# Softmax stage rebalanced between ScalarE and VectorE: denominator inverse as Ln/Exp on ScalarE, probability rounding on VectorE, step order revised

A Trainium2 kernel in raw Bass, reviewed for correctness before it was run.

## The reference

~~~python
import numpy as np
import jax
import jax.numpy as jnp
def _softmax(x, axis=-1):
    return jax.nn.softmax(x, axis=axis)
def _gelu(x):
    return jax.nn.gelu(x, approximate=True)
def _silu(x):
    return jax.nn.silu(x)
def _sigmoid(x):
    return jax.nn.sigmoid(x)
def _layernorm(x, axis=-1, eps=1e-05):
    m = jnp.mean(x, axis=axis, keepdims=True)
    v = jnp.var(x, axis=axis, keepdims=True)
    return (x - m) / jnp.sqrt(v + eps)
def _scatter_add(tgt, idx, src, axis=0):
    return tgt.at[idx].add(src)
def _segment_sum(src, seg, n):
    return jax.ops.segment_sum(src, seg, n)
kernel_name = 'mk_adaln_d1_jaxref_r8_f73b33'
def setup_inputs(seed: int=0):
    np.random.seed(seed)
    _w = jnp.asarray
    def _L0_attn_setup():
        import jax, jax.numpy as jnp
        import numpy as np
        HEADS = 16
        DIM_HEAD = 128
        SCALE = 16.0
        EPS = 1e-05
        def _layernorm(x, g):
            mu = jnp.mean(x, axis=-1, keepdims=True)
            var = jnp.mean((x - mu) ** 2, axis=-1, keepdims=True)
            return (x - mu) * jax.lax.rsqrt(var + EPS) * g
        def _l2norm(t):
            return t * jax.lax.rsqrt(jnp.sum(t * t, axis=-1, keepdims=True) + 1e-12)
        key = jax.random.key(seed)
        ks = jax.random.split(key, 5)
        B, N, dim = (2, 256, 256)
        hidden = HEADS * DIM_HEAD
        x = jax.random.normal(ks[0], (B, N, dim), dtype=jnp.float32)
        g_norm = jnp.ones((dim,), dtype=jnp.float32)
        Wq = jax.random.normal(ks[1], (dim, hidden), dtype=jnp.float32) * dim ** (-0.5)
        Wkv = jax.random.normal(ks[2], (dim, 2 * DIM_HEAD), dtype=jnp.float32) * dim ** (-0.5)
        Wout = jax.random.normal(ks[3], (hidden, dim), dtype=jnp.float32) * hidden ** (-0.5)
        g_out = jnp.ones((dim,), dtype=jnp.float32)
        return {'x': x, 'g_norm': g_norm, 'Wq': Wq, 'Wkv': Wkv, 'Wout': Wout, 'g_out': g_out}
    _L0_attn_in = _L0_attn_setup()
    def _L0_ffn_setup():
        import jax, jax.numpy as jnp
        import numpy as np
        DIM = 256
        N_EXPERTS = 8
        TOP_K = 2
        key = jax.random.key(seed)
        ks = jax.random.split(key, 5)
        x = jax.random.normal(ks[0], (4, 512, DIM), dtype=jnp.float32)
        W_up = jax.random.normal(ks[1], (DIM, DIM), dtype=jnp.float32) * (1.0 / np.sqrt(DIM))
        W_down = jax.random.normal(ks[2], (DIM, DIM), dtype=jnp.float32) * (1.0 / np.sqrt(DIM))
        W_gate = jax.random.normal(ks[3], (N_EXPERTS, DIM), dtype=jnp.float32) * (1.0 / np.sqrt(DIM))
        W_expert = jax.random.normal(ks[4], (DIM, DIM), dtype=jnp.float32) * (1.0 / np.sqrt(DIM))
        return {'x': x, 'W_up': W_up, 'W_down': W_down, 'W_gate': W_gate, 'W_expert': W_expert}
    _L0_ffn_in = _L0_ffn_setup()
    _L0_c = _w((lambda *s: np.random.randn(*s).astype(np.float32) * 0.05)(16, 256))
    _L0_wmod = _w((lambda *s: np.random.randn(*s).astype(np.float32) * 0.05)(256, 6 * 256) * 256 ** (-0.5))
    _d = {'L0_attn_x': _L0_attn_in['x'], 'L0_attn_g_norm': _L0_attn_in['g_norm'], 'L0_attn_Wq': _L0_attn_in['Wq'], 'L0_attn_Wkv': _L0_attn_in['Wkv'], 'L0_attn_Wout': _L0_attn_in['Wout'], 'L0_attn_g_out': _L0_attn_in['g_out'], 'L0_ffn_W_up': _L0_ffn_in['W_up'], 'L0_ffn_W_down': _L0_ffn_in['W_down'], 'L0_ffn_W_gate': _L0_ffn_in['W_gate'], 'L0_ffn_W_expert': _L0_ffn_in['W_expert'], 'L0_c': _L0_c, 'L0_wmod': _L0_wmod}
    _x0 = _d['L0_attn_x']
    _d['L0_attn_x'] = jax.random.normal(jax.random.fold_in(jax.random.key(seed), 1), (16, 256, 256), dtype=_x0.dtype)
    del _x0
    return _d
def reference(L0_attn_x, L0_attn_g_norm, L0_attn_Wq, L0_attn_Wkv, L0_attn_Wout, L0_attn_g_out, L0_ffn_W_up, L0_ffn_W_down, L0_ffn_W_gate, L0_ffn_W_expert, L0_c, L0_wmod):
    def _L0_attn_ref(x, g_norm, Wq, Wkv, Wout, g_out):
        import jax, jax.numpy as jnp
        import numpy as np
        HEADS = 16
        DIM_HEAD = 128
        SCALE = 16.0
        EPS = 1e-05
        def _layernorm(x, g):
            mu = jnp.mean(x, axis=-1, keepdims=True)
            var = jnp.mean((x - mu) ** 2, axis=-1, keepdims=True)
            return (x - mu) * jax.lax.rsqrt(var + EPS) * g
        def _l2norm(t):
            return t * jax.lax.rsqrt(jnp.sum(t * t, axis=-1, keepdims=True) + 1e-12)
        B, N, dim = x.shape
        xn = _layernorm(x, g_norm)
        q = xn @ Wq
        kv = xn @ Wkv
        k, v = (kv[..., :DIM_HEAD], kv[..., DIM_HEAD:])
        q = q.reshape(B, N, HEADS, DIM_HEAD).transpose(0, 2, 1, 3)
        q = q * SCALE
        q = _l2norm(q)
        k = _l2norm(k)
        s = jnp.sqrt(SCALE).astype(x.dtype)
        q = q * s
        k = k * s
        sim = jnp.einsum('bhid,bjd->bhij', q, k)
        attn = jax.nn.softmax(sim.astype(jnp.float32), axis=-1).astype(sim.dtype)
        out = jnp.einsum('bhij,bjd->bhid', attn, v)
        out = out.transpose(0, 2, 1, 3).reshape(B, N, HEADS * DIM_HEAD)
        out = out @ Wout
        return _layernorm(out, g_out)
    def _L0_ffn_ref(x, W_up, W_down, W_gate, W_expert):
        import jax, jax.numpy as jnp
        import numpy as np
        DIM = 256
        N_EXPERTS = 8
        TOP_K = 2
        logits = jnp.einsum('bsd,ed->bse', x, W_gate)
        routing_weights, selected_experts = jax.lax.top_k(logits, TOP_K)
        shared_out = jnp.einsum('bsd,od->bso', jax.nn.relu(jnp.einsum('bsd,od->bso', x, W_up)), W_down)
        rw = jax.nn.softmax(routing_weights, axis=-1)
        expert_out = jnp.einsum('bsd,do->bso', x, W_expert)
        moe_out = jnp.sum(rw, axis=-1, keepdims=True) * expert_out
        return shared_out + moe_out
    x = L0_attn_x
    mod = (_silu(L0_c) @ L0_wmod).reshape(L0_c.shape[0], 6, 1, -1)
    sa, ca, ga, sb, cb, gb = (mod[:, 0], mod[:, 1], mod[:, 2], mod[:, 3], mod[:, 4], mod[:, 5])
    ga = (2 * (ga >= 0) - 1) * jnp.maximum(jnp.abs(ga), 0.25)
    gb = (2 * (gb >= 0) - 1) * jnp.maximum(jnp.abs(gb), 0.25)
    h = _layernorm(x, axis=-1) * (1 + ca) + sa
    x = x + ga * _L0_attn_ref(h, L0_attn_g_norm, L0_attn_Wq, L0_attn_Wkv, L0_attn_Wout, L0_attn_g_out)
    h = _layernorm(x, axis=-1) * (1 + cb) + sb
    x = x + gb * _L0_ffn_ref(h, L0_ffn_W_up, L0_ffn_W_down, L0_ffn_W_gate, L0_ffn_W_expert)
    return x
_drawn_inputs = setup_inputs
def setup_inputs(seed=0):
    import zlib
    import numpy as np
    out = dict(_drawn_inputs(seed))
    spreads = {'L0_attn_g_norm': (1.0, 0.2), 'L0_attn_g_out': (1.0, 0.2)}
    factors = {}
    for name, (base, spread) in spreads.items():
        noise = np.random.default_rng([zlib.crc32(name.encode()), seed]).standard_normal(out[name].shape)
        drawn = base * np.exp(spread * noise) if base else spread * noise
        out[name] = jnp.asarray(drawn.astype(out[name].dtype))
    for name, factor in factors.items():
        out[name] = (out[name] * factor).astype(out[name].dtype)
    return out
~~~

## The kernel before

This version passed the check below.

Parts that the change does not touch are left out, as marked.

~~~python
from contextlib import ExitStack
import concourse.bass as bass
from concourse import mybir
F32 = mybir.dt.float32
F32R = mybir.dt.float32r
ALU = mybir.AluOpType
ACT = mybir.ActivationFunctionType
B, N, D = 16, 256, 256
HEADS, DH = 16, 128
P = 128
DC = D // P
PAIRS = B // 2
TOK = 2 * N
KT = N // P
TILES = TOK // P
EXPERTS = 8
EG = D + EXPERTS
LN_EPS = 1e-5
SCALE = 16.0
L2_EPS = 1e-12
ONE = 1.0 / SCALE
LN_OPS = 3 * TILES + 4
E_MOD = 12
MOD_FIX = 13
GATE = 4 + 5
def adaln_block(nc, x, g_norm_pc, wq, wkv, wo, g_out, wup_t, wdown_t, wgate_t, wexp, c_t, wmod, scratch, out):
# ... lines 27 to 29 left out
    with ExitStack() as ctx:
        def sb(name, shape, dt=F32):
            return ctx.enter_context(nc.sbuf_tensor(name, shape, dt))
        def psum(name, shape):
            return ctx.enter_context(nc.psum_tensor(name, shape, F32))
        def sem(name):
            return ctx.enter_context(nc.semaphore(name))
        ps_q = psum("ps_q", [P, TOK])
        ps_s = psum("ps_s", [P, TOK])
        ps_sim = psum("ps_sim", [P, KT, TOK])
        ps_o = psum("ps_o", [P, TOK])
        ps_out = psum("ps_out", [P, TILES, D])
        ps_x = psum("ps_x", [P, TOK])
# ... lines 43 to 73 left out
        q_h, q_l = sb("q_h", [P, TOK], F32R), sb("q_l", [P, TOK], F32R)
        pr = sb("pr", [P, KT, TOK])
        pr_h, pr_l = sb("pr_h", [P, 2, KT, TOK], F32R), sb("pr_l", [P, 2, KT, TOK], F32R)
        ss = sb("ss", [P, TOK])
        ss_h, ss_l = sb("ss_h", [P, TOK], F32R), sb("ss_l", [P, TOK], F32R)
        o_work = sb("o_work", [P, 2, TOK])
        rden, on = o_work[:, 0, :], o_work[:, 1, :]
        o_h, o_l = sb("o_h", [P, 2, TOK], F32R), sb("o_l", [P, 2, TOK], F32R)
        ln_p = (sb("st_p", [P, TILES, 6]), sb("mv_p", [P, TILES, 2]), sb("y0_p", [P, TILES]), sb("nf_p", [P, TILES]), sb("rs_p", [P, TILES]))
# ... lines 83 to 88 left out
        gout16 = sq[0:B, 0:D]
        mod_rows = (pr[0:B, :, :].rearrange("b c (k d) -> b (c k) d", d=D),
                    q_work[0:B, 0, :].rearrange("b (k d) -> b k d", d=D))
        c_in, gn_in, gout_in = sem("c_in"), sem("gn_in"), sem("gout_in")
        wmod_in = [sem(f"wmod_in{n}") for n in range(3)]
        wkv_in, w2_in = sem("wkv_in"), sem("w2_in")
        stage_in = [sem("stage_in0"), sem("stage_in1")]
        xin_in, moda_in, xres_in, modb_in = sem("xin_in"), sem("moda_in"), sem("xres_in"), sem("modb_in")
        out_stored, mod_stored = sem("out_stored"), sem("mod_stored")
        const_zero, const_done, ones_done, eps_done = sem("const_zero"), sem("const_done"), sem("ones_done"), sem("eps_done")
        w_hi, w_lo = sem("w_hi"), sem("w_lo")
        wkv_hi, wkv_lo = sem("wkv_hi"), sem("wkv_lo")
        w2_hi, w2_lo = sem("w2_hi"), sem("w2_lo")
        c_exp, c_chain, mod_mm, mod_fix = sem("c_exp"), sem("c_chain"), sem("mod_mm"), sem("mod_fix")
        p_ln, p_mod, p_rs = sem("p_ln"), sem("p_mod"), sem("p_rs")
        xt_tr, xnh_done, xnl_done = sem("xt_tr"), sem("xnh_done"), sem("xnl_done")
        xch_done, xcl_done = sem("xch_done"), sem("xcl_done")
        kproj_done, ksq_done, ksqh_done, ksql_done = sem("kproj_done"), sem("ksq_done"), sem("ksqh_done"), sem("ksql_done")
        ksum_done, kln_done, rk_done, kn_done, kh_done, kl_done = sem("ksum_done"), sem("kln_done"), sem("rk_done"), sem("kn_done"), sem("kh_done"), sem("kl_done")
        vproj_done, vt_done, vtr_done, vh_done, vl_done = sem("vproj_done"), sem("vt_done"), sem("vtr_done"), sem("vh_done"), sem("vl_done")
        qproj_done, sq_done, sqh_done, sql_done = sem("qproj_done"), sem("sq_done"), sem("sqh_done"), sem("sql_done")
        qsum_done, qln_done, rq_done, qn_done, qh_done, ql_done = sem("qsum_done"), sem("qln_done"), sem("rq_done"), sem("qn_done"), sem("qh_done"), sem("ql_done")
        sim_done, exp_done, ph_done, pl_done = sem("sim_done"), sem("exp_done"), sem("ph_done"), sem("pl_done")
        ss_done, ssh_done, ssl_done, den_done = sem("ss_done"), sem("ssh_done"), sem("ssl_done"), sem("den_done")
        av_done, rden_done, on_done, oh_done, ol_done = sem("av_done"), sem("rden_done"), sem("on_done"), sem("oh_done"), sem("ol_done")
        out_done = sem("out_done")
        oxa_done, oxd_done, e_ln, e_mod, e_rs = sem("oxa_done"), sem("oxd_done"), sem("e_ln"), sem("e_mod"), sem("e_rs")
        h_tr, hh_done, hl_done = sem("h_tr"), sem("hh_done"), sem("hl_done")
        up_done, rh_done, rl_done = sem("up_done"), sem("rh_done"), sem("rl_done")
        xg_done, ex_done, gate, gate_exp = sem("xg_done"), sem("ex_done"), sem("gate"), sem("gate_exp")
        shared_done, f_done = sem("shared_done"), sem("f_done")
        def after(eng, s, value):
            if isinstance(value, int) and value <= 0:
                return
            eng.wait_ge(s, value)
        class Step:
            def __init__(self, t, t16, h, first, last, past=False):
                self.t, self.t16, self.h, self.first, self.last, self.past = t, t16, h, first, last, past
            def n(self, d, per=1, k=None):
                k = per if k is None else k
                base = self.t16 if per == 1 else self.t * (HEADS * per)
                return base + (per * (self.h + d) + k)
            def has(self, d):
                if self.past:
                    return d < 0
                return not (self.first and self.h + d < 0) and not (self.last and self.h + d >= HEADS)
        def run(eng, step):
            for h in range(HEADS):
# ... lines 137 to 143 left out
        END = [Step(PAIRS, PAIRS * HEADS, h, False, True, past=True) for h in range(2)]
        START = [Step(0, 0, h, False, False) for h in (-2, -1)]
        block = ctx.enter_context(nc.Block())
        @block.sync
        def _(sp):
# ... lines 149 to 153 left out
            def load_late(w):
                after(sp, e_mod, w * E_MOD)
                sp.dma_start(mod_b, mod_v[w, :, 2:6, :].partition_broadcast(P)).then_inc(modb_in, 16)
                sp.dma_start(xres, x_v[w]).then_inc(xres_in, 16)
# ... lines 158 to 162 left out
            wmod_v = wmod.rearrange("(c p) n -> p c n", p=P)
            for n, place in enumerate((pr, q_work, o_work)):
                sp.dma_start(place[:, :, :], wmod_v[:, :, n * 512:(n + 1) * 512]).then_inc(wmod_in[n], 16)
            sp.dma_start(gout16, g_out.partition_broadcast(B)).then_inc(gout_in, 16)
# ... lines 167 to 179 left out
            for i, w in enumerate((None, wup_t, wdown_t)):
                after(sp, w2_lo, i)
                if w is None:
                    place = stage2[:, 0:DC * EG].rearrange("p (c n) -> p c n", c=DC)
# ... lines 184 to 200 left out
        def _(pe):
            def mm3(o, wh, wl, mh, ml, start, stop, **kw):
                pe.matmul(o, wh, mh, start=start, stop=False, **kw)
                pe.matmul(o, wh, ml, start=False, stop=False, **kw)
                return pe.matmul(o, wl, mh, start=False, stop=stop, **kw)
            def project(o, wh, wl, cols, xh, xl):
                for c in range(DC):
                    last = mm3(o, wh[:, c, cols], wl[:, c, cols], xh[:, c, :], xl[:, c, :], c == 0, c == DC - 1)
                return last
            def column_sums(hi, lo):
                pe.matmul(ps_s[:, :], ones[:, :], hi, start=True, stop=False)
                return pe.matmul(ps_s[:, :], ones[:, :], lo, start=False, stop=True)
            def scores(s):
                pe.wait_ge(ql_done, s.n(0))
                if s.h == 0:
                    pe.wait_ge(kl_done, s.t + 1)
                for c in range(KT):
                    after(pe, exp_done, s.n(-1, KT, c + 1))
                    for b in range(2):
                        kt = slice((b * KT + c) * P, (b * KT + c + 1) * P)
                        tok = slice(b * N, (b + 1) * N)
                        last = mm3(ps_sim[:, c, tok], k_h[:, kt], k_l[:, kt], q_h[:, tok], q_l[:, tok], True, True)
                    last.then_inc(sim_done, 1)
            def q_norm(s):
                pe.wait_ge(sql_done, s.n(1))
                after(pe, rden_done, s.n(-2))
                if s.h == HEADS - 1 and not s.last:
                    pe.wait_ge(kln_done, s.t + 2)
                column_sums(sq_h[:, :], sq_l[:, :]).then_inc(qsum_done, 1)
            def attend(s):
                pe.wait_ge(pl_done, s.n(-1, KT))
                after(pe, on_done, s.n(-2))
                if s.h == 1:
                    pe.wait_ge(vl_done, s.t + 1)
                par = (s.h - 1) % 2
                for b in range(2):
                    tok = slice(b * N, (b + 1) * N)
                    for c in range(KT):
                        i = b * KT + c
                        last = mm3(ps_o[:, tok], v_h[:, i, :], v_l[:, i, :], pr_h[:, par, c, tok], pr_l[:, par, c, tok],
                                   c == 0, c == KT - 1)
                last.then_inc(av_done, 1)
            def softmax_sums(s):
                pe.wait_ge(ssl_done, s.n(-1))
                if s.has(1):
                    pe.wait_ge(qln_done, s.n(1))
                column_sums(ss_h[:, :], ss_l[:, :]).then_inc(den_done, 1)
            def q_project(s):
                after(pe, qn_done, s.n(1))
                if s.h + 2 == HEADS:
                    pe.wait_ge(xch_done, s.t + 2)
# ... lines 252 to 254 left out
            def out_project(s):
                pe.wait_ge(ol_done, s.n(-2))
                if s.h == 2:
                    after(pe, oxa_done, s.t)
                    after(pe, oxd_done, s.t)
                    if s.first:
                        pe.wait_ge(w_lo, 4)
                h, par = (s.h - 2) % HEADS, s.h % 2
                for j in range(TILES):
                    tile = slice(j * P, (j + 1) * P)
                    last = mm3(ps_out[:, j, :], o_h[:, par, tile], o_l[:, par, tile], wo_h[:, h, :], wo_l[:, h, :],
                               h == 0 and j % 2 == 0, h == HEADS - 1, skip_group_check=True)
                last.then_inc(out_done, 1)
            def x_transpose(u, c):
                if c == 0:
                    pe.wait_ge(p_ln, u * (2 * LN_OPS) + 2 * LN_OPS)
                else:
                    pe.wait_ge(xnl_done, u * DC + c)
                for i in range(TILES):
                    last = pe.transpose(ps_x[:, i * P:(i + 1) * P], xin[:, i // KT, i % KT, c * P:(c + 1) * P], ident[:, :])
                last.then_inc(xt_tr, 1)
            def k_project(u):
                pe.wait_ge(xnl_done, u * DC + DC)
                project(ps_x[:, :], wkv_h, wkv_l, slice(0, DH), xn_h, xn_l).then_inc(kproj_done, 1)
            def k_norm(u, s):
                pe.wait_ge(ksql_done, u + 1)
                if s is not None:
                    after(pe, rden_done, s.n(-1))
                column_sums(ksq_h[:, :], ksq_l[:, :]).then_inc(ksum_done, 1)
            def v_project(u):
                pe.wait_ge(kn_done, u + 1)
                project(ps_x[:, :], wkv_h, wkv_l, slice(DH, 2 * DH), xn_h, xn_l).then_inc(vproj_done, 1)
            def v_transpose(u):
                pe.wait_ge(vt_done, u + 1)
                for i in range(TILES):
                    last = pe.transpose(ps_x[:, i * P:(i + 1) * P], vt[:, i * P:(i + 1) * P], ident[:, :])
                last.then_inc(vtr_done, 1)
            def h_transpose(w, c):
                if c == 0:
                    pe.wait_ge(e_mod, w * E_MOD + 8)
                    if isinstance(w, int) and w == PAIRS - 1:
                        pe.wait_ge(f_done, w * TILES)
                    else:
                        pe.wait_ge(vl_done, w + 2)
                else:
                    pe.wait_ge(hl_done, w * DC + c)
                for i in range(TILES):
                    last = pe.transpose(ps_x[:, i * P:(i + 1) * P], ox[:, i // KT, i % KT, c * P:(c + 1) * P], ident[:, :])
                last.then_inc(h_tr, 1)
            def up(w, m):
                if m == 0:
# ... lines 306 to 374 left out
            def step(s):
                scores(s)
                if s.has(1):
                    q_norm(s)
                piece_a(s)
                if s.has(-1):
                    attend(s)
                    softmax_sums(s)
                if s.has(2):
                    q_project(s)
                if s.has(-2):
                    out_project(s)
                piece_b(s)
            pe.wait_ge(c_chain, 3)
            for n, (place, bank) in enumerate(((pr, ps_sim[:, 0, :]), (q_work, ps_sim[:, 1, :]), (o_work, ps_o[:, :]))):
                pe.wait_ge(wmod_in[n], 16)
                for c in range(DC):
# ... lines 392 to 409 left out
            run(pe, step)
            attend(END[0])
            softmax_sums(END[0])
            out_project(END[0])
            out_project(END[1])
            w = PAIRS - 1
            h_transpose(w, 0)
            h_transpose(w, 1)
            up(w, 0)
            up(w, 1)
            for j in range(TILES):
                expert(w, j)
            shared(w, 0)
            shared(w, 1)
        @block.scalar
        def _(act):
            def copy(o, i, **kw):
                return act.activation(o, i, ACT.Copy, **kw)
            def exps(s):
                for c in range(KT):
                    act.wait_ge(sim_done, s.n(0, KT, c + 1))
                    after(act, pl_done, s.n(-1, KT, c + 1))
                    if c == 0:
                        after(act, ss_done, s.n(-1))
                    act.activation(pr[:, c, :], ps_sim[:, c, :], ACT.Exp).then_inc(exp_done, 1)
            def p_hi(s):
                after(act, av_done, s.n(-2))
                for c in range(KT):
                    act.wait_ge(exp_done, s.n(0, KT, c + 1))
                    copy(pr_h[:, s.h % 2, c, :], pr[:, c, :]).then_inc(ph_done, 1)
            def rsqrt(o, i, eps, ln_sem, done_sem, count):
                act.activation(o, i, ACT.Ln, bias=eps[:, :]).then_inc(ln_sem, 1)
                act.wait_ge(ln_sem, count)
                act.activation(o, o, ACT.Exp, scale=-0.5).then_inc(done_sem, 1)
            def q_rsqrt(s):
                act.wait_ge(qsum_done, s.n(1))
                after(act, qn_done, s.n(0))
                rsqrt(rq, ps_s[:, :], eps_q, qln_done, rq_done, s.n(1))
            def o_hi(s):
                act.wait_ge(on_done, s.n(-1))
                after(act, out_done, s.n(-3))
                copy(o_h[:, (s.h - 1) % 2, :], on).then_inc(oh_done, 1)
            def squares(s):
                act.wait_ge(qproj_done, s.n(2))
                after(act, sql_done, s.n(1))
                act.activation(sq[:, :], ps_q[:, :], ACT.Square).then_inc(sq_done, 1)
                after(act, qsum_done, s.n(1))
                act.activation(sq_h[:, :], ps_q[:, :], ACT.Square).then_inc(sqh_done, 1)
            def xn_hi(u, c):
                act.wait_ge(xt_tr, u * DC + c + 1)
                if c == 0:
                    after(act, vproj_done, u)
                    after(act, xcl_done, u)
                copy(xn_h[:, c, :], ps_x[:, :], scale=gn[:, c:c + 1]).then_inc(xnh_done, 1)
            def x_move(u, s):
                if s is not None:
                    act.wait_ge(qproj_done, s.n(2))
                act.wait_ge(xnh_done, u * DC + DC)
                copy(xc_h[:, :, :], xn_h[:, :, :].bitcast(F32)).then_inc(xch_done, 1)
            def k_squares(u):
                act.wait_ge(kproj_done, u + 1)
                act.activation(ksq, ps_x[:, :], ACT.Square).then_inc(ksq_done, 1)
                act.activation(ksq_h[:, :], ps_x[:, :], ACT.Square).then_inc(ksqh_done, 1)
            def k_rsqrt(u):
                act.wait_ge(ksum_done, u + 1)
                act.wait_ge(ksql_done, u + 1)
                rsqrt(kr, ps_s[:, :], eps_k, kln_done, rk_done, u + 1)
            def ln_rsqrt(ln, ln_sem, ln_count, ln_chain, count):
                _, mv, y0, _, _ = ln
                act.wait_ge(ln_sem, ln_count)
                act.activation(y0[:, :], mv[:, :, 1], ACT.Ln, bias=eps_ln[:, :]).then_inc(ln_chain, 1)
                act.wait_ge(ln_chain, count + 1)
                act.activation(y0[:, :], y0[:, :], ACT.Exp, scale=-0.5).then_inc(ln_chain, 1)
            def p_rsqrt(u, k):
                ln_rsqrt(ln_p, p_ln, u * (2 * LN_OPS) + (k * LN_OPS + 2 * TILES), p_rs, u * 4 + 2 * k)
            def e_rsqrt(w, k):
                ln_rsqrt(ln_e, e_ln, w * (2 * LN_OPS) + (k * LN_OPS + 2 * TILES), e_rs, w * 4 + 2 * k)
            def k_hi(u, s):
                act.wait_ge(kn_done, u + 1)
                if s is not None:
                    act.wait_ge(sim_done, s.n(0, KT))
                copy(k_h[:, :], kn).then_inc(kh_done, 1)
            def v_copy(u):
                act.wait_ge(vproj_done, u + 1)
                act.wait_ge(kn_done, u + 1)
                copy(vt, ps_x[:, :]).then_inc(vt_done, 1)
            def v_hi(u, s):
                act.wait_ge(vtr_done, u + 1)
                if s is not None:
                    after(act, av_done, s.n(-1))
                copy(v_h[:, :, :].rearrange("p i d -> p (i d)"), ps_x[:, :]).then_inc(vh_done, 1)
            def take_out(w, s):
                act.wait_ge(out_done, s.n(-2))
                after(act, out_stored, w * 16)
                copy(ox[:, 0, :, :], ps_out[:, 0:KT, :]).then_inc(oxa_done, 1)
            def h_hi(w, c):
                act.wait_ge(h_tr, w * DC + c + 1)
                if c == 0:
                    after(act, xg_done, w * TILES)
                copy(ht_h[:, c, :], ps_x[:, :]).then_inc(hh_done, 1)
            def relu_hi(w, m):
                act.wait_ge(up_done, w * DC + m + 1)
                if m == 0:
                    after(act, shared_done, w * 2)
                act.activation(rt_h[:, m, :], ps_x[:, :], ACT.Relu).then_inc(rh_done, 1)
            def take_expert(w, j):
                act.wait_ge(xg_done, w * TILES + j + 1)
                if j == 0:
                    after(act, f_done, w * TILES)
                copy(ex[:, j, :], ps_x[:, 0:EG]).then_inc(ex_done, 1)
            def gate_exps(w):
                act.wait_ge(gate, w * GATE + 5)
                act.activation(g_e[:, :, :], g_d[:, :, :], ACT.Exp).then_inc(gate_exp, 1)
            def consume_a(s):
                h, t = s.h, s.t
# ... lines 525 to 553 left out
                        relu_hi(t - 1, 1)
                    if h == 9:
                        take_expert(t - 1, 1)
                    if h == 10:
                        take_expert(t - 1, 3)
                    if h == 11:
                        gate_exps(t - 1)
                if not s.last:
                    if h == 6:
                        p_rsqrt(t + 1, 0)
                    if h == 10:
                        p_rsqrt(t + 1, 1)
                    if h == 12:
                        xn_hi(t + 1, 0)
                    if h == 13:
                        x_move(t + 1, s)
                        k_squares(t + 1)
                    if h == 14:
                        k_rsqrt(t + 1)
            def step(s):
                exps(s)
                if s.has(1):
                    q_rsqrt(s)
                p_hi(s)
                consume_a(s)
                if s.has(-1):
                    o_hi(s)
                if s.has(2):
                    squares(s)
                consume_b(s)
            act.wait_ge(c_in, 16)
            act.activation(c_e[:, :, :], c_sb[:, :, :], ACT.Exp, scale=-1.0).then_inc(c_exp, 1)
            act.wait_ge(eps_done, 3)
            p_rsqrt(0, 0)
            act.wait_ge(wkv_in, 16)
            copy(wkv_h[:, :, :], ss[:, :].rearrange("p (c n) -> p c n", c=DC)).then_inc(wkv_hi, 1)
            act.wait_ge(stage_in[0], 16)
            copy(wq_h[:, 0, :], late[:, 0, :]).then_inc(w_hi, 1)
            act.wait_ge(stage_in[1], 16)
            copy(wq_h[:, 1, :], late[:, 1, :]).then_inc(w_hi, 1)
            p_rsqrt(0, 1)
            act.wait_ge(gn_in, 16)
            xn_hi(0, 0)
            xn_hi(0, 1)
            x_move(0, None)
            k_squares(0)
            k_rsqrt(0)
            v_copy(0)
            k_hi(0, None)
            v_hi(0, None)
            for i in range(2):
                act.wait_ge(stage_in[i], 32)
                copy(wo_h[:, 8 * i:8 * (i + 1), :], late[:, i, :].rearrange("p (h n) -> p h n", n=D)).then_inc(w_hi, 1)
                if i == 1:
                    q_rsqrt(START[1])
                squares(START[i])
            run(act, step)
            o_hi(END[0])
            take_out(PAIRS - 1, END[1])
            e_rsqrt(PAIRS - 1, 0)
            e_rsqrt(PAIRS - 1, 1)
            for c in range(DC):
                h_hi(PAIRS - 1, c)
            for m in range(DC):
                relu_hi(PAIRS - 1, m)
            for j in range(TILES):
                take_expert(PAIRS - 1, j)
            gate_exps(PAIRS - 1)
        @block.vector
        def _(dve):
            def sub(o, a, b):
                return dve.tensor_tensor(o, a, b, ALU.subtract)
            def ln_stats(src, ln, s, base):
                st, mv, _, nf, _ = ln
                for i in range(TILES):
                    dve.bn_stats(st[:, i, :], src[:, i // KT, i % KT, :]).then_inc(s, 1)
                dve.wait_ge(s, base + TILES)
                dve.memset(nf[:, :], 0.0)
                for i in range(TILES):
                    dve.bn_aggr(mv[:, i, :], st[:, i, :]).then_inc(s, 1)
            def ln_apply(src, dst, ln, s, base, guess, guess_count):
                _, mv, y0, nf, rs = ln
                dve.wait_ge(guess, guess_count)
                k = base + 2 * TILES
                dve.scalar_tensor_tensor(nf[:, :], mv[:, :, 1], LN_EPS, y0[:, :], ALU.add, ALU.mult).then_inc(s, 1)
                dve.wait_ge(s, k + 1)
                dve.tensor_tensor(nf[:, :], nf[:, :], y0[:, :], ALU.mult).then_inc(s, 1)
                dve.wait_ge(s, k + 2)
                dve.tensor_scalar(nf[:, :], nf[:, :], -0.5, 1.5, ALU.mult, ALU.add).then_inc(s, 1)
                dve.wait_ge(s, k + 3)
                dve.tensor_tensor(rs[:, :], nf[:, :], y0[:, :], ALU.mult).then_inc(s, 1)
                dve.wait_ge(s, k + 4)
                for i in range(TILES):
                    dve.tensor_scalar(dst[:, i // KT, i % KT, :], src[:, i // KT, i % KT, :], mv[:, i, 0:1], rs[:, i:i + 1],
                                      ALU.subtract, ALU.mult).then_inc(s, 1)
            def q_norms(s):
                dve.wait_ge(rq_done, s.n(1))
                dve.tensor_tensor(qn, ps_q[:, :], rq, ALU.mult).then_inc(qn_done, 1)
                dve.wait_ge(qn_done, s.n(1))
                after(dve, sim_done, s.n(0, KT))
                dve.tensor_copy(q_h[:, :], qn).then_inc(qh_done, 1)
            def ss_hi(s):
                dve.wait_ge(ss_done, s.n(0))
                after(dve, den_done, s.n(-1))
                dve.tensor_copy(ss_h[:, :], ss[:, :]).then_inc(ssh_done, 1)
            def q_lo(s):
                dve.wait_ge(qh_done, s.n(1))
                sub(q_l[:, :], qn, q_h[:, :].bitcast(F32)).then_inc(ql_done, 1)
            def p_lo(s, c):
                dve.wait_ge(ph_done, s.n(0, KT, c + 1))
                sub(pr_l[:, s.h % 2, c, :], pr[:, c, :], pr_h[:, s.h % 2, c, :].bitcast(F32)).then_inc(pl_done, 1)
            def o_norm(s):
                dve.wait_ge(den_done, s.n(-1))
                dve.reciprocal(rden, ps_s[:, :]).then_inc(rden_done, 1)
                dve.wait_ge(rden_done, s.n(-1))
                dve.wait_ge(av_done, s.n(-1))
                after(dve, oh_done, s.n(-2))
                after(dve, ol_done, s.n(-2))
                dve.scalar_tensor_tensor(on, ps_o[:, :], ONE, rden, ALU.mult, ALU.mult).then_inc(on_done, 1)
            def o_lo(s):
                dve.wait_ge(oh_done, s.n(-1))
                par = (s.h - 1) % 2
                sub(o_l[:, par, :], on, o_h[:, par, :].bitcast(F32)).then_inc(ol_done, 1)
            def first_norm(u):
                dve.wait_ge(xin_in, u * 16 + 16)
                ln_stats(xin, ln_p, p_ln, u * (2 * LN_OPS))
            def first_apply(u):
                ln_apply(xin, xin, ln_p, p_ln, u * (2 * LN_OPS), p_rs, u * 4 + 2)
            def second_norm(u):
                dve.wait_ge(p_mod, u * 4 + 4)
                ln_stats(xin, ln_p, p_ln, u * (2 * LN_OPS) + LN_OPS)
            def second_apply(u):
                ln_apply(xin, xin, ln_p, p_ln, u * (2 * LN_OPS) + LN_OPS, p_rs, u * 4 + 4)
            def xn_lo(u, c):
                dve.wait_ge(xnh_done, u * DC + c + 1)
                dve.scalar_tensor_tensor(xn_l[:, c, :], ps_x[:, :], gn[:, c:c + 1], xn_h[:, c, :].bitcast(F32),
                                         ALU.mult, ALU.subtract).then_inc(xnl_done, 1)
            def x_move(u, s):
                if s is not None:
                    dve.wait_ge(qproj_done, s.n(2))
                dve.wait_ge(xnl_done, u * DC + DC)
                dve.tensor_copy(xc_l[:, :, :], xn_l[:, :, :].bitcast(F32)).then_inc(xcl_done, 1)
            def k_norms(u):
                dve.wait_ge(rk_done, u + 1)
                dve.tensor_tensor(kn, ps_x[:, :], kr, ALU.mult).then_inc(kn_done, 1)
            def k_lo(u):
                dve.wait_ge(kh_done, u + 1)
# ... lines 701 to 705 left out
            def take_out(w, s):
                dve.wait_ge(out_done, s.n(-2))
                after(dve, out_stored, w * 16)
                dve.tensor_copy(ox[:, 1, :, :], ps_out[:, KT:2 * KT, :]).then_inc(oxd_done, 1)
            def third_norm(w):
# ... lines 711 to 735 left out
            def gate_weight(w):
                dve.wait_ge(gate_exp, w + 1)
                dve.tensor_tensor(g_s[:, :], g_e[:, :, 0], g_e[:, :, 1], ALU.add).then_inc(gate, 1)
                dve.wait_ge(gate, w * GATE + 6)
                dve.reciprocal(g_i[:, :], g_s[:, :]).then_inc(gate, 1)
                dve.wait_ge(gate, w * GATE + 7)
                dve.tensor_tensor(g_r[:, :, :], g_e[:, :, :], g_i[:, :].unsqueeze(2).to_broadcast([P, TILES, 2]),
                                  ALU.mult).then_inc(gate, 1)
                dve.wait_ge(gate, w * GATE + 8)
                dve.tensor_tensor(g_w[:, :], g_r[:, :, 0], g_r[:, :, 1], ALU.add).then_inc(gate, 1)
            def combine(w, b):
# ... lines 747 to 749 left out
                for j in range(KT):
                    i = b * KT + j
                    dve.scalar_tensor_tensor(ox[:, b, j, :], ex[:, i, 0:D], g_w[:, i:i + 1], ps_x[:, j * D:(j + 1) * D],
                                             ALU.mult, ALU.add).then_inc(f_done, 1)
            def consume_a(s):
                h, t = s.h, s.t
# ... lines 756 to 784 left out
                    if h == 0:
                        v_lo(t)
                    if h == 1:
                        take_out(t - 1, s)
                    if h == 4:
                        fourth_norm(t - 1)
                    if h == 7:
                        h_lo(t - 1, 1)
                    if h == 8:
                        relu_lo(t - 1, 1)
                    if h == 10:
                        gate_top(t - 1)
                    if h == 11:
                        gate_weight(t - 1)
                        combine(t - 1, 0)
                if not s.last:
                    if h == 12:
                        xn_lo(t + 1, 0)
                    if h == 13:
                        x_move(t + 1, s)
                    if h == 14:
                        k_norms(t + 1)
            def step(s):
                if s.has(1):
                    q_norms(s)
                p_lo(s, 0)
                if s.has(-1):
                    o_norm(s)
                if s.has(1):
                    q_lo(s)
                consume_a(s)
                ss_hi(s)
                p_lo(s, 1)
                if s.has(-1):
                    o_lo(s)
                consume_b(s)
            dve.memset(eps_ln[:, :], LN_EPS).then_inc(eps_done, 1)
            dve.memset(eps_q[:, :], L2_EPS / (SCALE * SCALE) * ONE).then_inc(eps_done, 1)
            dve.memset(eps_k[:, :], L2_EPS * ONE).then_inc(eps_done, 1)
            dve.memset(fones, ONE).then_inc(ones_done, 1)
            dve.wait_ge(ones_done, 1)
            dve.tensor_copy(ones[:, :], fones).then_inc(ones_done, 1)
            dve.wait_ge(c_exp, 1)
            dve.tensor_scalar(c_e[:, :, :], c_e[:, :, :], 1.0, None, ALU.add).then_inc(c_chain, 1)
            dve.wait_ge(c_chain, 1)
            dve.reciprocal(c_s[:, :, :], c_e[:, :, :]).then_inc(c_chain, 1)
            dve.wait_ge(c_chain, 2)
            dve.tensor_tensor(c_s[:, :, :], c_sb[:, :, :], c_s[:, :, :], ALU.mult).then_inc(c_chain, 1)
            first_norm(0)
            first_apply(0)
            dve.wait_ge(wkv_hi, 1)
            sub(wkv_l[:, :, :], ss[:, :].rearrange("p (c n) -> p c n", c=DC), wkv_h[:, :, :].bitcast(F32)).then_inc(wkv_lo, 1)
            banks = (ps_sim[0:B, 0, :], ps_sim[0:B, 1, :], ps_o[0:B, :])
            m = mod_a[0:B, :, :, :].rearrange("b e k d -> b (e k) d")
            dve.wait_ge(mod_mm, 3)
            dve.wait_ge(gout_in, 16)
# ... lines 841 to 850 left out
            for k, src in ((2, banks[1][:, 0:D]), (5, banks[2][:, D:2 * D])):
                fix(dve.tensor_scalar(m[:, 0, :], src, 0.0, 2.0, ALU.is_ge, ALU.mult))
                fix(dve.scalar_tensor_tensor(m[:, 1, :], m[:, 0, :], -1.0, src, ALU.add, ALU.mult))
                fix(dve.tensor_scalar(m[:, 1, :], m[:, 1, :], 0.25, None, ALU.max))
                fix(dve.scalar_tensor_tensor(row(k), m[:, 0, :], -1.0, m[:, 1, :], ALU.add, ALU.mult))
            fix(dve.tensor_tensor(row(2), row(2), gout16, ALU.mult))
            fix(dve.tensor_copy(row(3), banks[1][:, D:2 * D]))
            fix(dve.tensor_scalar(row(4), banks[2][:, 0:D], 1.0, None, ALU.add))
# ... lines 859 to 877 left out
            run(dve, step)
            o_norm(END[0])
            o_lo(END[0])
            w = PAIRS - 1
            take_out(w, END[1])
            third_norm(w)
            third_apply(w)
# ... lines 885 to 895 left out
        def _(pool):
# ... lines 897 to 900 left out
            def p_sum(s):
                pool.wait_ge(exp_done, s.n(0, KT))
                after(pool, ssl_done, s.n(-1))
                tt(ss[:, :], pr[:, 0, :], pr[:, 1, :], ALU.add).then_inc(ss_done, 1)
            def ss_lo(s):
                pool.wait_ge(ssh_done, s.n(0))
# ... lines 907 to 910 left out
            def modulate_in(u):
                pool.wait_ge(p_ln, u * (2 * LN_OPS) + LN_OPS)
                pool.wait_ge(moda_in, u * 16 + 16)
                for b in range(2):
                    tt(xin[:, b, :, :], xin[:, b, :, :], rows(mod_a[:, b, 1, :]), ALU.mult).then_inc(p_mod, 1)
                for b in range(2):
                    pool.wait_ge(p_mod, u * 4 + (b + 1))
# ... lines 918 to 921 left out
            def residual(w):
# ... lines 923 to 925 left out
                for b in range(2):
                    tt(ox[:, b, :, :], ox[:, b, :, :], rows(mod_b[:, b, 0, :]), ALU.mult).then_inc(e_mod, 1)
                for b in range(2):
                    pool.wait_ge(e_mod, w * E_MOD + (b + 1))
                    tt(xres[:, b, :, :], xres[:, b, :, :], ox[:, b, :, :], ALU.add).then_inc(e_mod, 1)
            def modulate_mlp(w):
                pool.wait_ge(e_ln, w * (2 * LN_OPS) + 2 * LN_OPS)
                for b in range(2):
                    tt(ox[:, b, :, :], ox[:, b, :, :], rows(mod_b[:, b, 2, :]), ALU.mult).then_inc(e_mod, 1)
                for b in range(2):
                    pool.wait_ge(e_mod, w * E_MOD + (4 + b + 1))
                    tt(ox[:, b, :, :], ox[:, b, :, :], rows(mod_b[:, b, 1, :]), ALU.add).then_inc(e_mod, 1)
            def finish(w):
                for b in range(2):
                    pool.wait_ge(f_done, w * TILES + (b + 1) * KT)
                    tt(ox[:, b, :, :], ox[:, b, :, :], rows(mod_b[:, b, 3, :]), ALU.mult).then_inc(e_mod, 1)
                for b in range(2):
                    pool.wait_ge(e_mod, w * E_MOD + (8 + b + 1))
                    tt(ox[:, b, :, :], ox[:, b, :, :], xres[:, b, :, :], ALU.add).then_inc(e_mod, 1)
            def step(s):
# ... lines 946 to 949 left out
                ss_lo(s)
                if s.has(2):
                    sq_lo(s)
                if not s.first:
# ... lines 954 to 987 left out
def kernel(L0_attn_x, L0_attn_g_norm, L0_attn_Wq, L0_attn_Wkv, L0_attn_Wout, L0_attn_g_out, L0_ffn_W_up,
# ... lines 989 to 999 left out
    args = [nc.dram_tensor(name, a.shape, mybir.dt.from_np(a.dtype), kind="ExternalInput").ap()
            for name, a in arrays.items()]
    scratch = nc.dram_tensor("modulation", (B, 6, D), F32, kind="Internal").ap()
    out = nc.dram_tensor("out", (B, N, D), F32, kind="ExternalOutput").ap()
# ... lines 1004 to 1007 left out
~~~

## The change

The change evens the per-head load of two engines. The softmax denominator's inverse leaves VectorE and becomes `exp(-ln(16*ps_s))` on ScalarE, which also folds in the 1/16 carried by the ones matrix. The float32r rounding of the probabilities moves to VectorE as a `tensor_copy`. TensorE gets the `ps_s` bank back as soon as the Ln has read it, through a new semaphore `dln_done`, and the activation table set that holds both Ln and Exp is loaded once at the start.

~~~diff
--- before.py
+++ after.py
@@ -109,9 +109,9 @@
         qproj_done, sq_done, sqh_done, sql_done = sem("qproj_done"), sem("sq_done"), sem("sqh_done"), sem("sql_done")
         qsum_done, qln_done, rq_done, qn_done, qh_done, ql_done = sem("qsum_done"), sem("qln_done"), sem("rq_done"), sem("qn_done"), sem("qh_done"), sem("ql_done")
         sim_done, exp_done, ph_done, pl_done = sem("sim_done"), sem("exp_done"), sem("ph_done"), sem("pl_done")
         ss_done, ssh_done, ssl_done, den_done = sem("ss_done"), sem("ssh_done"), sem("ssl_done"), sem("den_done")
-        av_done, rden_done, on_done, oh_done, ol_done = sem("av_done"), sem("rden_done"), sem("on_done"), sem("oh_done"), sem("ol_done")
+        av_done, dln_done, rden_done, on_done, oh_done, ol_done = sem("av_done"), sem("dln_done"), sem("rden_done"), sem("on_done"), sem("oh_done"), sem("ol_done")
         out_done = sem("out_done")
         oxa_done, oxd_done, e_ln, e_mod, e_rs = sem("oxa_done"), sem("oxd_done"), sem("e_ln"), sem("e_mod"), sem("e_rs")
         h_tr, hh_done, hl_done = sem("h_tr"), sem("hh_done"), sem("hl_done")
         up_done, rh_done, rl_done = sem("up_done"), sem("rh_done"), sem("rl_done")
@@ -222,9 +222,9 @@
                         last = mm3(ps_sim[:, c, tok], k_h[:, kt], k_l[:, kt], q_h[:, tok], q_l[:, tok], True, True)
                     last.then_inc(sim_done, 1)
             def q_norm(s):
                 pe.wait_ge(sql_done, s.n(1))
-                after(pe, rden_done, s.n(-2))
+                after(pe, dln_done, s.n(-2))
                 if s.h == HEADS - 1 and not s.last:
                     pe.wait_ge(kln_done, s.t + 2)
                 column_sums(sq_h[:, :], sq_l[:, :]).then_inc(qsum_done, 1)
             def attend(s):
@@ -278,9 +278,9 @@
                 project(ps_x[:, :], wkv_h, wkv_l, slice(0, DH), xn_h, xn_l).then_inc(kproj_done, 1)
             def k_norm(u, s):
                 pe.wait_ge(ksql_done, u + 1)
                 if s is not None:
-                    after(pe, rden_done, s.n(-1))
+                    after(pe, dln_done, s.n(-1))
                 column_sums(ksq_h[:, :], ksq_l[:, :]).then_inc(ksum_done, 1)
             def v_project(u):
                 pe.wait_ge(kn_done, u + 1)
                 project(ps_x[:, :], wkv_h, wkv_l, slice(DH, 2 * DH), xn_h, xn_l).then_inc(vproj_done, 1)
@@ -431,13 +431,14 @@
                     after(act, pl_done, s.n(-1, KT, c + 1))
                     if c == 0:
                         after(act, ss_done, s.n(-1))
                     act.activation(pr[:, c, :], ps_sim[:, c, :], ACT.Exp).then_inc(exp_done, 1)
-            def p_hi(s):
-                after(act, av_done, s.n(-2))
-                for c in range(KT):
-                    act.wait_ge(exp_done, s.n(0, KT, c + 1))
-                    copy(pr_h[:, s.h % 2, c, :], pr[:, c, :]).then_inc(ph_done, 1)
+            def den_recip(s):
+                act.wait_ge(den_done, s.n(-1))
+                after(act, on_done, s.n(-2))
+                act.activation(rden, ps_s[:, :], ACT.Ln, scale=1 / ONE).then_inc(dln_done, 1)
+                act.wait_ge(dln_done, s.n(-1))
+                act.activation(rden, rden, ACT.Exp, scale=-1.0).then_inc(rden_done, 1)
             def rsqrt(o, i, eps, ln_sem, done_sem, count):
                 act.activation(o, i, ACT.Ln, bias=eps[:, :]).then_inc(ln_sem, 1)
                 act.wait_ge(ln_sem, count)
                 act.activation(o, o, ACT.Exp, scale=-0.5).then_inc(done_sem, 1)
@@ -573,15 +574,16 @@
             def step(s):
                 exps(s)
                 if s.has(1):
                     q_rsqrt(s)
-                p_hi(s)
                 consume_a(s)
                 if s.has(-1):
+                    den_recip(s)
                     o_hi(s)
                 if s.has(2):
                     squares(s)
                 consume_b(s)
+            act.preload_act_table_set("natural_log_exp_and_others")
             act.wait_ge(c_in, 16)
             act.activation(c_e[:, :, :], c_sb[:, :, :], ACT.Exp, scale=-1.0).then_inc(c_exp, 1)
             act.wait_ge(eps_done, 3)
             p_rsqrt(0, 0)
@@ -607,8 +609,9 @@
                 if i == 1:
                     q_rsqrt(START[1])
                 squares(START[i])
             run(act, step)
+            den_recip(END[0])
             o_hi(END[0])
             take_out(PAIRS - 1, END[1])
             e_rsqrt(PAIRS - 1, 0)
             e_rsqrt(PAIRS - 1, 1)
@@ -658,19 +661,21 @@
                 dve.tensor_copy(ss_h[:, :], ss[:, :]).then_inc(ssh_done, 1)
             def q_lo(s):
                 dve.wait_ge(qh_done, s.n(1))
                 sub(q_l[:, :], qn, q_h[:, :].bitcast(F32)).then_inc(ql_done, 1)
+            def p_hi(s, c):
+                dve.wait_ge(exp_done, s.n(0, KT, c + 1))
+                after(dve, av_done, s.n(-2))
+                dve.tensor_copy(pr_h[:, s.h % 2, c, :], pr[:, c, :]).then_inc(ph_done, 1)
             def p_lo(s, c):
                 dve.wait_ge(ph_done, s.n(0, KT, c + 1))
                 sub(pr_l[:, s.h % 2, c, :], pr[:, c, :], pr_h[:, s.h % 2, c, :].bitcast(F32)).then_inc(pl_done, 1)
             def o_norm(s):
-                dve.wait_ge(den_done, s.n(-1))
-                dve.reciprocal(rden, ps_s[:, :]).then_inc(rden_done, 1)
                 dve.wait_ge(rden_done, s.n(-1))
                 dve.wait_ge(av_done, s.n(-1))
                 after(dve, oh_done, s.n(-2))
                 after(dve, ol_done, s.n(-2))
-                dve.scalar_tensor_tensor(on, ps_o[:, :], ONE, rden, ALU.mult, ALU.mult).then_inc(on_done, 1)
+                dve.tensor_tensor(on, ps_o[:, :], rden, ALU.mult).then_inc(on_done, 1)
             def o_lo(s):
                 dve.wait_ge(oh_done, s.n(-1))
                 par = (s.h - 1) % 2
                 sub(o_l[:, par, :], on, o_h[:, par, :].bitcast(F32)).then_inc(ol_done, 1)
@@ -804,17 +809,18 @@
                         x_move(t + 1, s)
                     if h == 14:
                         k_norms(t + 1)
             def step(s):
+                p_hi(s, 0)
+                p_hi(s, 1)
+                p_lo(s, 0)
                 if s.has(1):
                     q_norms(s)
-                p_lo(s, 0)
-                if s.has(-1):
-                    o_norm(s)
-                if s.has(1):
                     q_lo(s)
                 consume_a(s)
                 ss_hi(s)
+                if s.has(-1):
+                    o_norm(s)
                 p_lo(s, 1)
                 if s.has(-1):
                     o_lo(s)
                 consume_b(s)
~~~

## The check

The check is the build for the chip, then a run in the instruction-level simulator with its race detector on. The run must end, and the outputs must be finite and agree with the reference within bounds. The ways it can end:

A. it passes
B. a data race: two accesses to the same memory (SBUF, PSUM or DRAM) that nothing orders, a PSUM bank conflict among them
C. a semaphore race: a wait that different increments can meet, or an increment or clear that is not ordered with a wait and can change what the wait sees
D. deadlock or hang: instructions wait on each other for ever, whether the build finds the cycle, the simulator stops, or the run times out
E. NaN or inf turns up in an output or on the way
F. wrong values: finite, but they differ from the reference by more than the check allows
G. a read of memory that was never written or still holds another tile's data, or an access out of bounds
H. the build refuses the kernel: no space, an operand or instruction that the hardware rules do not allow, or a check of the builder such as low-precision accumulation
I. the chip stops the program with an error

## The review, before the run

The riskiest parts are the `ps_s` bank handover and the new order of ScalarE against VectorE, so they come first.

**`ps_s`.** TensorE writes it in `q_norm`, `softmax_sums` and `k_norm`; now only ScalarE reads it.
- `q_norm(s)` overwrites the sums of head h-2. It waits `after(pe, dln_done, s.n(-2))`, which the Ln in `den_recip(s-1)` raises.
- `softmax_sums` waits `qln_done` when a query norm precedes it. In the last trip at h=15 there is none, but `attend` has waited `on_done` for head 13. That needs `rden_done`, which needs the Ln.
- `k_norm` waits `dln_done` at `s.n(-1)`. Its old wait at that value shows it sits after `softmax_sums`, so the wait can be met.

**`rden`.** Ln writes it after `after(act, on_done, s.n(-2))`, so its last reader has finished. The in-place Exp waits `dln_done`, and `o_norm` waits `rden_done`. The first write over the `wmod` staging follows TensorE's reads through `den_done`.

**`pr`, `pr_h`, `pr_l`.** `p_hi` waits `exp_done` per chunk and `av_done` at `s.n(-2)`, which frees the parity slot of both halves. `p_lo` waits `ph_done` although both are now on VectorE. `exps` overwrites `pr` after `pl_done`, which implies that `p_hi` finished, and after `ss_done` for the GpSimd sum.

**Counts.** `dln_done` and `rden_done` rise once per head. The first trip skips h=0 and `END[0]` supplies head 127, giving 128. `den_recip(END[0])` waits `den_done` 128 and `on_done` 127, and both are reached. `ph_done` still gets two per head, 256 in all. One more semaphore brings the total to about 95, against the 256 on the core in the Trainium skill's overview page, of which some are reserved.

**Deadlock.** `o_norm(s)` now follows VectorE `consume_a(s)` and `ss_hi(s)`, and it needs ScalarE's `den_recip(s)`, which follows ScalarE `consume_a(s)`.
- `den_done` for head h-1 needs `pl_done`, `ssl_done`, `on_done` and `dln_done` from step s-1, plus `qln_done` from `q_rsqrt(s)`, which precedes `den_recip`. There is no cycle.
- `ss_hi(s)` needs `p_sum(s)` and `den_done`, neither of which needs `o_norm(s)`.
- A cycle would close if VectorE `consume_a(s)` waited on ScalarE `consume_b(s)`, or on GpSimd work placed after `sq_lo(s)` in the same step. `sq_lo` hangs on `squares`, then `o_hi`, then `o_norm`.
- The visible halves pair up: `xn_hi`/`xn_lo` at 12, `k_rsqrt`/`k_norms` at 14, `gate_exps`/`gate_weight` at 11. `fourth_norm`, which waits on GpSimd, is in `consume_b`.
- `second_norm` waits on `modulate_in`. `p_rsqrt(t+1, 0)` at 6 and `p_rsqrt(t+1, 1)` at 10 leave several steps for `first_apply`, `modulate_in` and `second_norm`, so a clash in one step is unlikely, though those lines are not shown.
- Nothing shows `k_hi` in `consume_b`; its visible non-last entries end at h=14. `k_hi` and `k_lo` therefore most likely meet in `consume_a` at 15.

**Numerics.** The ones matrix holds 1/16, so `ps_s` is sum/16. `scale=1 / ONE` is 16, which gives `rden` = 1/sum. Dropping `ONE` from `o_norm` is therefore consistent. Scores stay within ±16, so the sum lies between about 3e-5 and 2.3e9, where Ln and Exp are finite. A typical ln of about 6.5 rounds by about 2.4e-7. The query and key norms already use unrefined Ln/Exp.

**Operand rules.** `tensor_copy` to float32r is already used for `q_h`. `tensor_tensor(on, ps_o, rden)` has one PSUM input. The Exp and Ln forms match existing calls, apart from an immediate scale and no bias on the new Ln.

**Tables.** The ScalarE page lists `natural_log_exp_and_others` as holding exp and ln, and cheap functions are in every set.

**Least trust.** `act.preload_act_table_set("natural_log_exp_and_others")` is a builder call with no other use here. If the method or name were refused, the build would stop. The unseen `consume_a` bodies come next.

A 0.72, B 0.05, C 0.01, D 0.08, E 0.01, F 0.03, G 0.01, H 0.08, I 0.01

Forecast: A

## The result

The version passed the check.

## Which parts matter

Each of these was run through the same check:

- the change without its part at lines 666 to 672 (from `dve.wait_ge(den_done, s.n(-1))`) of the kernel before: failed with a data race ("PsumBankConflict: PSUM bank conflict (core 0): Activation READ(ps_s) and the earlier DVE READ(ps_s) both use PSUM bank 1, partitions 0-31, and nothing orders them: the earlier instruction is DVE instruction #85 and engine Activation is only synchronized with DVE instructions through #77. Two engines may not access one 2048-byte PSUM bank within the same 32-partition quadrant at the same time, reads included and whether or not their bytes overlap (here partitions 0-127 on DVE and 0-127 on Activation): the bank is one single-ported RAM per partition and th")

## Why

**`ps_s` has one reading engine.** TensorE writes the bank in `q_norm`, `softmax_sums` and `k_norm`. In the code shown, the `Ln` in `den_recip` and the `Ln` inside `rsqrt` are now its only readers, all on ScalarE. Ordering TensorE against ScalarE is therefore enough, and `dln_done` does it for the softmax sums from the moment of the `Ln`, beside the existing `qln_done` and `kln_done` for the query and key sums.

The run with a part left out decides this point. There `o_norm` kept `dve.reciprocal(rden, ps_s[:, :])` while `den_recip` read the same sums. The check reported "Activation READ(ps_s) and the earlier DVE READ(ps_s) both use PSUM bank 1", with nothing ordering them. Two reads are enough for a conflict. That mixture also raises `rden_done` twice per head, but the bank conflict is what the check reported.

**The count on `dln_done`.** In one TensorE step, `q_norm(s)` comes before `softmax_sums(s)`. When `q_norm(s)` starts, the last softmax sums written to the bank are those of head h-2 (at h = 15, except in the last trip, the key sums have followed them, and the `kln_done` wait covers those), so `after(pe, dln_done, s.n(-2))` is the right count. A wait at `s.n(-1)` would hang: the waiter is `q_norm(s)`, and the `Ln` that would release it needs `softmax_sums(s)`, later on the same engine (not run). `k_norm` waits at `s.n(-1)`, and the version ran to its end with it.

**The tail.** In the last trip at h = 15, `s.has(1)` is false, so `softmax_sums` does not wait for `qln_done`. `attend(s)` has already waited for `on_done` of head 13, which implies that head's `Ln`. For `END[0]` the same wait is 128 - 2 + 1 = 127. `den_recip(END[0])` brings `dln_done` to 128. Without that call, `o_norm(END[0])` on VectorE would wait for a 128th `rden_done` that never comes (not run).

**`rden`.** The `Ln` overwrites it after `after(act, on_done, s.n(-2))`, so `o_norm` has finished with the previous head. The `Exp` waits for `dln_done` before working in place, and `o_norm` waits for `rden_done`.

**The probability buffers.** `p_hi` waits for `av_done` at `s.n(-2)`, the last use of the same parity slot. `p_lo` waits for `ph_done`, so `pl_done` also covers the reads of `pr` by `p_hi`. The existing `pl_done` wait in `exps` therefore still protects `pr`.

**No cycle.** On ScalarE, `exps(s)` and `q_rsqrt(s)` come before `den_recip(s)`. On VectorE, `p_hi`, `q_norms` and `ss_hi` come before `o_norm(s)`, which waits for `den_recip(s)`. `den_recip(s)` needs `softmax_sums(s)`. Besides the work before it on TensorE, that depends on `p_lo(s-1, 1)`, on `ssl_done` of head h-1, on `on_done` of head h-2 and on this step's `q_rsqrt`. None of the waits shown lies behind `o_norm(s)`. The run ended, which also covers the bodies of `consume_a` and `piece_a` that are left out.

**Numbers.** `ones` holds 1/16, so `scale=1 / ONE` gives the log of the true sum, and `o_norm` rightly drops its `ONE`. Keeping both would scale the attention output by 1/16. The reference then applies `_layernorm(out, g_out)`, which would hide much of that except against `EPS` (not run). Scores lie within ±16, so the sum stays between about 3e-5 and 2.3e9.

**Not settled.** Only one part was left out in a run. The need for each of the other waits is read from the code. Nothing shown measures speed or says whether the table preload matters.

## On a chip

The inverse now depends on the chip's Ln and Exp tables: the Trainium skill's "ScalarE: Activation LUTs" page gives exp errors of up to 165 ULP, measured for inputs in [1,2), and nothing shown says whether the simulator reproduces them. Nothing shown tells whether the preloaded set stays active throughout on a chip, or whether the new split is faster.

## The review in hindsight

The forecast was right. The step that decided it was "TensorE writes it in `q_norm`, `softmax_sums` and `k_norm`; now only ScalarE reads it", followed by matching each TensorE wait to the `Ln` it needs. The run with the `o_norm` part left out shows that the change fails when VectorE's read of the bank stays, unordered, beside the new one.

The review stated the fact without saying what it protects against. A second reader on VectorE that nothing orders against ScalarE collides with it even though neither writes; the kernel before had readers on both engines and passed. The least-trust place, `act.preload_act_table_set`, turned out harmless: the build accepted it. A clash in the hidden `consume_a` bodies was left at "unlikely", and the passing run met none.

## What to carry to other kernels

When a reader of a PSUM bank moves from one engine to another, check that the old engine's read is really gone, or is ordered against the new one. The run above shows that two unordered reads of one bank, in the same 32-partition quadrant, on two engines fail the check. When a bank is released by a new semaphore, follow the order of writers within one step to find which trip's value the wait must name, and count the tail calls as well as the loop.
